# Software-pipelining the small-table lookup: broadcasts issued ahead across tiles, one squared-difference buffer, split table load, and a rebalanced step schedule over the tensor, scalar and vector engines

A Trainium2 kernel in raw Bass, reviewed for correctness before it was run.

## The reference

~~~python
import numpy as np
import jax
import jax.numpy as jnp
def _softmax(x, axis=-1):
    return jax.nn.softmax(x, axis=axis)
def _gelu(x):
    return jax.nn.gelu(x, approximate=True)
def _silu(x):
    return jax.nn.silu(x)
def _sigmoid(x):
    return jax.nn.sigmoid(x)
def _layernorm(x, axis=-1, eps=1e-05):
    m = jnp.mean(x, axis=axis, keepdims=True)
    v = jnp.var(x, axis=axis, keepdims=True)
    return (x - m) / jnp.sqrt(v + eps)
def _scatter_add(tgt, idx, src, axis=0):
    return tgt.at[idx].add(src)
def _segment_sum(src, seg, n):
    return jax.ops.segment_sum(src, seg, n)
kernel_name = 'mk_dlrm_tower_d1_rec_r8_f0e18f'
def setup_inputs(seed: int=0):
    np.random.seed(seed)
    _w = jnp.asarray
    def _rec_inputs():
        import jax
        import jax.numpy as jnp
        _tk = jax.random.key(seed)
        dense_ctx = jax.random.normal(jax.random.fold_in(_tk, 190), (512, 16), jnp.float32)
        ids = jnp.stack([jax.random.randint(jax.random.fold_in(_tk, 200 + f), (512,), 0, v, jnp.int32) for f, v in enumerate([1250, 125000, 125000, 125000, 12500, 125000, 1000, 1250, 125000, 1000, 1000, 125000, 1250, 1250, 1250, 125000, 1000, 1000, 12500, 125000, 125000, 1250, 1250, 12500, 1250, 12500, 1000, 1000, 1000, 1250, 1250, 125000, 1250, 1250, 12500, 12500, 125000, 125000, 1250, 1000, 125000, 12500, 1000, 12500, 1000, 125000, 12500, 1250, 1250, 12500])], axis=1)
        tbl_0 = 0.05 * jax.random.normal(jax.random.fold_in(_tk, 500 + 0), (1250, 16), jnp.float32)
        tbl_1 = 0.05 * jax.random.normal(jax.random.fold_in(_tk, 500 + 1), (125000, 16), jnp.float32)
        tbl_2 = 0.05 * jax.random.normal(jax.random.fold_in(_tk, 500 + 2), (125000, 16), jnp.float32)
        tbl_3 = 0.05 * jax.random.normal(jax.random.fold_in(_tk, 500 + 3), (125000, 16), jnp.float32)
        tbl_4 = 0.05 * jax.random.normal(jax.random.fold_in(_tk, 500 + 4), (12500, 16), jnp.float32)
        tbl_5 = 0.05 * jax.random.normal(jax.random.fold_in(_tk, 500 + 5), (125000, 16), jnp.float32)
        tbl_6 = 0.05 * jax.random.normal(jax.random.fold_in(_tk, 500 + 6), (1000, 16), jnp.float32)
        tbl_7 = 0.05 * jax.random.normal(jax.random.fold_in(_tk, 500 + 7), (1250, 16), jnp.float32)
        tbl_8 = 0.05 * jax.random.normal(jax.random.fold_in(_tk, 500 + 8), (125000, 16), jnp.float32)
        tbl_9 = 0.05 * jax.random.normal(jax.random.fold_in(_tk, 500 + 9), (1000, 16), jnp.float32)
        tbl_10 = 0.05 * jax.random.normal(jax.random.fold_in(_tk, 500 + 10), (1000, 16), jnp.float32)
        tbl_11 = 0.05 * jax.random.normal(jax.random.fold_in(_tk, 500 + 11), (125000, 16), jnp.float32)
        tbl_12 = 0.05 * jax.random.normal(jax.random.fold_in(_tk, 500 + 12), (1250, 16), jnp.float32)
        tbl_13 = 0.05 * jax.random.normal(jax.random.fold_in(_tk, 500 + 13), (1250, 16), jnp.float32)
        tbl_14 = 0.05 * jax.random.normal(jax.random.fold_in(_tk, 500 + 14), (1250, 16), jnp.float32)
        tbl_15 = 0.05 * jax.random.normal(jax.random.fold_in(_tk, 500 + 15), (125000, 16), jnp.float32)
        tbl_16 = 0.05 * jax.random.normal(jax.random.fold_in(_tk, 500 + 16), (1000, 16), jnp.float32)
        tbl_17 = 0.05 * jax.random.normal(jax.random.fold_in(_tk, 500 + 17), (1000, 16), jnp.float32)
        tbl_18 = 0.05 * jax.random.normal(jax.random.fold_in(_tk, 500 + 18), (12500, 16), jnp.float32)
        tbl_19 = 0.05 * jax.random.normal(jax.random.fold_in(_tk, 500 + 19), (125000, 16), jnp.float32)
        tbl_20 = 0.05 * jax.random.normal(jax.random.fold_in(_tk, 500 + 20), (125000, 16), jnp.float32)
        tbl_21 = 0.05 * jax.random.normal(jax.random.fold_in(_tk, 500 + 21), (1250, 16), jnp.float32)
        tbl_22 = 0.05 * jax.random.normal(jax.random.fold_in(_tk, 500 + 22), (1250, 16), jnp.float32)
        tbl_23 = 0.05 * jax.random.normal(jax.random.fold_in(_tk, 500 + 23), (12500, 16), jnp.float32)
        tbl_24 = 0.05 * jax.random.normal(jax.random.fold_in(_tk, 500 + 24), (1250, 16), jnp.float32)
        tbl_25 = 0.05 * jax.random.normal(jax.random.fold_in(_tk, 500 + 25), (12500, 16), jnp.float32)
        tbl_26 = 0.05 * jax.random.normal(jax.random.fold_in(_tk, 500 + 26), (1000, 16), jnp.float32)
        tbl_27 = 0.05 * jax.random.normal(jax.random.fold_in(_tk, 500 + 27), (1000, 16), jnp.float32)
        tbl_28 = 0.05 * jax.random.normal(jax.random.fold_in(_tk, 500 + 28), (1000, 16), jnp.float32)
        tbl_29 = 0.05 * jax.random.normal(jax.random.fold_in(_tk, 500 + 29), (1250, 16), jnp.float32)
        tbl_30 = 0.05 * jax.random.normal(jax.random.fold_in(_tk, 500 + 30), (1250, 16), jnp.float32)
        tbl_31 = 0.05 * jax.random.normal(jax.random.fold_in(_tk, 500 + 31), (125000, 16), jnp.float32)
        tbl_32 = 0.05 * jax.random.normal(jax.random.fold_in(_tk, 500 + 32), (1250, 16), jnp.float32)
        tbl_33 = 0.05 * jax.random.normal(jax.random.fold_in(_tk, 500 + 33), (1250, 16), jnp.float32)
        tbl_34 = 0.05 * jax.random.normal(jax.random.fold_in(_tk, 500 + 34), (12500, 16), jnp.float32)
        tbl_35 = 0.05 * jax.random.normal(jax.random.fold_in(_tk, 500 + 35), (12500, 16), jnp.float32)
        tbl_36 = 0.05 * jax.random.normal(jax.random.fold_in(_tk, 500 + 36), (125000, 16), jnp.float32)
        tbl_37 = 0.05 * jax.random.normal(jax.random.fold_in(_tk, 500 + 37), (125000, 16), jnp.float32)
        tbl_38 = 0.05 * jax.random.normal(jax.random.fold_in(_tk, 500 + 38), (1250, 16), jnp.float32)
        tbl_39 = 0.05 * jax.random.normal(jax.random.fold_in(_tk, 500 + 39), (1000, 16), jnp.float32)
        tbl_40 = 0.05 * jax.random.normal(jax.random.fold_in(_tk, 500 + 40), (125000, 16), jnp.float32)
        tbl_41 = 0.05 * jax.random.normal(jax.random.fold_in(_tk, 500 + 41), (12500, 16), jnp.float32)
        tbl_42 = 0.05 * jax.random.normal(jax.random.fold_in(_tk, 500 + 42), (1000, 16), jnp.float32)
        tbl_43 = 0.05 * jax.random.normal(jax.random.fold_in(_tk, 500 + 43), (12500, 16), jnp.float32)
        tbl_44 = 0.05 * jax.random.normal(jax.random.fold_in(_tk, 500 + 44), (1000, 16), jnp.float32)
        tbl_45 = 0.05 * jax.random.normal(jax.random.fold_in(_tk, 500 + 45), (125000, 16), jnp.float32)
        tbl_46 = 0.05 * jax.random.normal(jax.random.fold_in(_tk, 500 + 46), (12500, 16), jnp.float32)
        tbl_47 = 0.05 * jax.random.normal(jax.random.fold_in(_tk, 500 + 47), (1250, 16), jnp.float32)
        tbl_48 = 0.05 * jax.random.normal(jax.random.fold_in(_tk, 500 + 48), (1250, 16), jnp.float32)
        tbl_49 = 0.05 * jax.random.normal(jax.random.fold_in(_tk, 500 + 49), (12500, 16), jnp.float32)
        _rk = jax.random.fold_in(_tk, 7)
        W_top1 = 0.0283866 * jax.random.normal(jax.random.fold_in(_tk, 801), (1241, 512), jnp.float32)
        W_top2 = 0.0441942 * jax.random.normal(jax.random.fold_in(_tk, 802), (512, 256), jnp.float32)
        W_top3 = 0.0625 * jax.random.normal(jax.random.fold_in(_tk, 803), (256, 1), jnp.float32)
        b_top1 = jnp.zeros((512,), jnp.float32)
        b_top2 = jnp.zeros((256,), jnp.float32)
        return (dense_ctx, ids, tbl_0, tbl_1, tbl_2, tbl_3, tbl_4, tbl_5, tbl_6, tbl_7, tbl_8, tbl_9, tbl_10, tbl_11, tbl_12, tbl_13, tbl_14, tbl_15, tbl_16, tbl_17, tbl_18, tbl_19, tbl_20, tbl_21, tbl_22, tbl_23, tbl_24, tbl_25, tbl_26, tbl_27, tbl_28, tbl_29, tbl_30, tbl_31, tbl_32, tbl_33, tbl_34, tbl_35, tbl_36, tbl_37, tbl_38, tbl_39, tbl_40, tbl_41, tbl_42, tbl_43, tbl_44, tbl_45, tbl_46, tbl_47, tbl_48, tbl_49, W_top1, b_top1, W_top2, b_top2, W_top3)
    dense_ctx, ids, tbl_0, tbl_1, tbl_2, tbl_3, tbl_4, tbl_5, tbl_6, tbl_7, tbl_8, tbl_9, tbl_10, tbl_11, tbl_12, tbl_13, tbl_14, tbl_15, tbl_16, tbl_17, tbl_18, tbl_19, tbl_20, tbl_21, tbl_22, tbl_23, tbl_24, tbl_25, tbl_26, tbl_27, tbl_28, tbl_29, tbl_30, tbl_31, tbl_32, tbl_33, tbl_34, tbl_35, tbl_36, tbl_37, tbl_38, tbl_39, tbl_40, tbl_41, tbl_42, tbl_43, tbl_44, tbl_45, tbl_46, tbl_47, tbl_48, tbl_49, W_top1, b_top1, W_top2, b_top2, W_top3 = _rec_inputs()
    def _L0_rec_setup():
        import jax, jax.numpy as jnp
        import numpy as np
        _NUM_FIELDS = 50
        _I_IDX, _J_IDX = np.triu_indices(_NUM_FIELDS, k=1)
        key = jax.random.key(seed)
        x = jax.random.normal(key, (2048, _NUM_FIELDS, 16), dtype=jnp.float32)
        return {'x': x}
    _L0_rec_all = _L0_rec_setup()
    _L0_rec_in = {k: v for k, v in _L0_rec_all.items() if k in ()}
    del _L0_rec_all
    return {'dense_ctx': dense_ctx, 'ids': ids, 'tbl_0': tbl_0, 'tbl_1': tbl_1, 'tbl_2': tbl_2, 'tbl_3': tbl_3, 'tbl_4': tbl_4, 'tbl_5': tbl_5, 'tbl_6': tbl_6, 'tbl_7': tbl_7, 'tbl_8': tbl_8, 'tbl_9': tbl_9, 'tbl_10': tbl_10, 'tbl_11': tbl_11, 'tbl_12': tbl_12, 'tbl_13': tbl_13, 'tbl_14': tbl_14, 'tbl_15': tbl_15, 'tbl_16': tbl_16, 'tbl_17': tbl_17, 'tbl_18': tbl_18, 'tbl_19': tbl_19, 'tbl_20': tbl_20, 'tbl_21': tbl_21, 'tbl_22': tbl_22, 'tbl_23': tbl_23, 'tbl_24': tbl_24, 'tbl_25': tbl_25, 'tbl_26': tbl_26, 'tbl_27': tbl_27, 'tbl_28': tbl_28, 'tbl_29': tbl_29, 'tbl_30': tbl_30, 'tbl_31': tbl_31, 'tbl_32': tbl_32, 'tbl_33': tbl_33, 'tbl_34': tbl_34, 'tbl_35': tbl_35, 'tbl_36': tbl_36, 'tbl_37': tbl_37, 'tbl_38': tbl_38, 'tbl_39': tbl_39, 'tbl_40': tbl_40, 'tbl_41': tbl_41, 'tbl_42': tbl_42, 'tbl_43': tbl_43, 'tbl_44': tbl_44, 'tbl_45': tbl_45, 'tbl_46': tbl_46, 'tbl_47': tbl_47, 'tbl_48': tbl_48, 'tbl_49': tbl_49, 'W_top1': W_top1, 'b_top1': b_top1, 'W_top2': W_top2, 'b_top2': b_top2, 'W_top3': W_top3}
def reference(dense_ctx, ids, tbl_0, tbl_1, tbl_2, tbl_3, tbl_4, tbl_5, tbl_6, tbl_7, tbl_8, tbl_9, tbl_10, tbl_11, tbl_12, tbl_13, tbl_14, tbl_15, tbl_16, tbl_17, tbl_18, tbl_19, tbl_20, tbl_21, tbl_22, tbl_23, tbl_24, tbl_25, tbl_26, tbl_27, tbl_28, tbl_29, tbl_30, tbl_31, tbl_32, tbl_33, tbl_34, tbl_35, tbl_36, tbl_37, tbl_38, tbl_39, tbl_40, tbl_41, tbl_42, tbl_43, tbl_44, tbl_45, tbl_46, tbl_47, tbl_48, tbl_49, W_top1, b_top1, W_top2, b_top2, W_top3):
    import jax
    import jax.numpy as jnp
    def _L0_rec_ref(x):
        import jax, jax.numpy as jnp
        import numpy as np
        _NUM_FIELDS = 50
        _I_IDX, _J_IDX = np.triu_indices(_NUM_FIELDS, k=1)
        gram = jnp.einsum('bid,bjd->bij', x, x)
        return gram[:, _I_IDX, _J_IDX]
    e = jnp.stack([tbl_0[ids[:, 0]], tbl_1[ids[:, 1]], tbl_2[ids[:, 2]], tbl_3[ids[:, 3]], tbl_4[ids[:, 4]], tbl_5[ids[:, 5]], tbl_6[ids[:, 6]], tbl_7[ids[:, 7]], tbl_8[ids[:, 8]], tbl_9[ids[:, 9]], tbl_10[ids[:, 10]], tbl_11[ids[:, 11]], tbl_12[ids[:, 12]], tbl_13[ids[:, 13]], tbl_14[ids[:, 14]], tbl_15[ids[:, 15]], tbl_16[ids[:, 16]], tbl_17[ids[:, 17]], tbl_18[ids[:, 18]], tbl_19[ids[:, 19]], tbl_20[ids[:, 20]], tbl_21[ids[:, 21]], tbl_22[ids[:, 22]], tbl_23[ids[:, 23]], tbl_24[ids[:, 24]], tbl_25[ids[:, 25]], tbl_26[ids[:, 26]], tbl_27[ids[:, 27]], tbl_28[ids[:, 28]], tbl_29[ids[:, 29]], tbl_30[ids[:, 30]], tbl_31[ids[:, 31]], tbl_32[ids[:, 32]], tbl_33[ids[:, 33]], tbl_34[ids[:, 34]], tbl_35[ids[:, 35]], tbl_36[ids[:, 36]], tbl_37[ids[:, 37]], tbl_38[ids[:, 38]], tbl_39[ids[:, 39]], tbl_40[ids[:, 40]], tbl_41[ids[:, 41]], tbl_42[ids[:, 42]], tbl_43[ids[:, 43]], tbl_44[ids[:, 44]], tbl_45[ids[:, 45]], tbl_46[ids[:, 46]], tbl_47[ids[:, 47]], tbl_48[ids[:, 48]], tbl_49[ids[:, 49]]], axis=1)
    z = _L0_rec_ref(e)
    z = z.reshape(z.shape[0], -1)
    h = jnp.concatenate([z, dense_ctx], axis=1)
    h = jnp.maximum(h @ W_top1 + b_top1, 0.0)
    h = jnp.maximum(h @ W_top2 + b_top2, 0.0)
    y = h @ W_top3
    return y
_drawn_inputs = setup_inputs
def setup_inputs(seed=0):
    import zlib
    import numpy as np
    out = dict(_drawn_inputs(seed))
    spreads = {'b_top1': (0.0, 0.1), 'b_top2': (0.0, 0.1)}
    factors = {'tbl_0': 5.47,
     'tbl_1': 4.897,
     'tbl_2': 4.37,
     'tbl_3': 4.44,
     'tbl_4': 4.58,
     'tbl_5': 4.837,
     'tbl_6': 4.315,
     'tbl_7': 4.59,
     'tbl_8': 4.895,
     'tbl_9': 4.638,
     'tbl_10': 4.604,
     'tbl_11': 4.541,
     'tbl_12': 4.307,
     'tbl_13': 4.873,
     'tbl_14': 4.717,
     'tbl_15': 4.489,
     'tbl_16': 4.89,
     'tbl_17': 4.095,
     'tbl_18': 4.721,
     'tbl_19': 5.069,
     'tbl_20': 4.494,
     'tbl_21': 4.711,
     'tbl_22': 4.774,
     'tbl_23': 5.031,
     'tbl_24': 4.527,
     'tbl_25': 4.565,
     'tbl_26': 4.634,
     'tbl_27': 5.207,
     'tbl_28': 4.58,
     'tbl_29': 4.836,
     'tbl_30': 4.932,
     'tbl_31': 5.642,
     'tbl_32': 5.038,
     'tbl_33': 4.625,
     'tbl_34': 5.383,
     'tbl_35': 4.492,
     'tbl_36': 4.617,
     'tbl_37': 4.506,
     'tbl_38': 4.659,
     'tbl_39': 4.278,
     'tbl_40': 4.789,
     'tbl_41': 5.145,
     'tbl_42': 4.726,
     'tbl_43': 4.671,
     'tbl_44': 4.854,
     'tbl_45': 4.564,
     'tbl_46': 4.642,
     'tbl_47': 4.179,
     'tbl_48': 4.746,
     'tbl_49': 4.822}
    for name, (base, spread) in spreads.items():
        noise = np.random.default_rng([zlib.crc32(name.encode()), seed]).standard_normal(out[name].shape)
        drawn = base * np.exp(spread * noise) if base else spread * noise
        out[name] = jnp.asarray(drawn.astype(out[name].dtype))
    for name, factor in factors.items():
        out[name] = (out[name] * factor).astype(out[name].dtype)
    return out
~~~

## The kernel before

This version passed the check below.

~~~python
from contextlib import ExitStack
import numpy as np
import concourse.bass as bass
from concourse import mybir
P = 128
B = 512
TILES = B // P
F = 50
D = 16
ROWS = [1250, 125000, 125000, 125000, 12500, 125000, 1000, 1250, 125000, 1000, 1000, 125000, 1250,
        1250, 1250, 125000, 1000, 1000, 12500, 125000, 125000, 1250, 1250, 12500, 1250, 12500, 1000,
        1000, 1000, 1250, 1250, 125000, 1250, 1250, 12500, 12500, 125000, 125000, 1250, 1000, 125000,
        12500, 1000, 12500, 1000, 125000, 12500, 1250, 1250, 12500]
R = 10
SMALL = [f for f in range(F) if ROWS[f] <= R * P]
LARGE = [f for f in range(F) if ROWS[f] > R * P]
SLOTS = SMALL + LARGE
NS = len(SMALL)
NL = len(LARGE)
H1 = 512
H2 = 256
Q = 4
QP = P // Q
HALF = QP // 2
SEG = 64
WIDE = F - 1 - QP
CH = WIDE
JU = HALF // 2
UNITS = 2 * (Q // 2)
BC = 4
SC = 3
LEAD = [0, 5, 5, 6]
NBC = -(-NS // BC)
NSC = -(-NS // SC)
ROUND = 1.5 * 2 ** 23
def field_groups(size):
    return [(a, min(a + size, NS)) for a in range(0, NS, size)]
def build_tower(nc, ids, ids_t, ctx_t, small, w1, w2, b2, w3, ident_in, iota_in, out, *tables):
    f32 = mybir.dt.float32
    bf16 = mybir.dt.bfloat16
    i32 = mybir.dt.int32
    ALU = mybir.AluOpType
    ACT = mybir.ActivationFunctionType
    AX = mybir.AxisListType
    ctx = ExitStack()
    with ctx:
        def sb(name, shape, dt=f32):
            return ctx.enter_context(nc.sbuf_tensor(name, shape, dt))
        def ps(name, shape):
            return ctx.enter_context(nc.psum_tensor(name, shape, f32))
        def sem(name):
            return ctx.enter_context(nc.semaphore(name))
        ids_sb = sb("ids_sb", [P, TILES, F], i32)
        ids_t_sb = sb("ids_t_sb", [NS, B], i32)
        ident = sb("ident", [P, P])
        iota = sb("iota", [P, 2 + R])
        table = sb("table", [P, NS, R * D])
        w1_sb = sb("w1_sb", [P, CH, H1])
        w2_sb = sb("w2_sb", [P, H1 // P, H2])
        b2_sb = sb("b2_sb", [1, H2])
        w3_sb = sb("w3_sb", [P, H2])
        select = sb("select", [NS, NS, P], bf16)
        quot_f = sb("quot_f", [NS, B])
        quot_t = sb("quot_t", [NS, B], bf16)
        quot = sb("quot", [P, TILES, NS])
        rem = sb("rem", [P, TILES, NS])
        mask = sb("mask", [P, TILES, NS, R])
        onehot = sb("onehot", [P, 2, NS, P])
        square = sb("square", [P, 3, BC * P])
        picked = sb("picked", [P, 3, SC, D, R])
        zeros = sb("zeros", [P, D])
        emb = sb("emb", [P, TILES, F, 2 * D])
        cols = sb("cols", [P, 2, QP, F])
        z = sb("z", [P, 2, CH, P])
        ones = sb("ones", [1, P])
        h1 = sb("h1", [P, H1])
        h1t = sb("h1t", [P, H1 // P, P])
        h2w = sb("h2w", [P, H2])
        y = sb("y", [P, TILES])
        gram = ps("gram", [P, Q, 512])
        p1 = ps("p1", [P, H1])
        pt = ps("pt", [P, H1 // P, P])
        psm = ps("psm", [P, 2, 512])
        ids_loaded = sem("ids_loaded")
        ids_t_loaded = sem("ids_t_loaded")
        consts_loaded = sem("consts_loaded")
        tables_loaded = sem("tables_loaded")
        w1_loaded = sem("w1_loaded")
        w2_loaded = sem("w2_loaded")
        ctx_loaded = [sem(f"ctx_loaded{i}") for i in range(2)]
        gathered = [sem(f"gathered{t}") for t in range(TILES)]
        select_ready = sem("select_ready")
        quot_ready = sem("quot_ready")
        z_cleared = sem("z_cleared")
        bcast_made = sem("bcast_made")
        bcast_used = sem("bcast_used")
        onehot_ready = sem("onehot_ready")
        rows_made = sem("rows_made")
        rows_used = sem("rows_used")
        folded = sem("folded")
        zeros_ready = sem("zeros_ready")
        padded = sem("padded")
        z_padded = sem("z_padded")
        cols_ready = sem("cols_ready")
        gram_made = sem("gram_made")
        z_low = sem("z_low")
        z_high = sem("z_high")
        z_used = sem("z_used")
        h1_ready = sem("h1_ready")
        h1t_made = sem("h1t_made")
        h1t_ready = sem("h1t_ready")
        p2_made = sem("p2_made")
        p2_used = sem("p2_used")
        y_ready = sem("y_ready")
        stored = sem("stored")
        act_step = sem("act_step")
        dve_step = sem("dve_step")
        block = ctx.enter_context(nc.Block())
        pt_flat = pt[:].rearrange("p k b -> p (k b)")
        def copy_unit(copy, t, u, h):
            r, qp = divmod(u, Q // 2)
            base = SEG * h
            zt = z[:, t % 2, :, :].rearrange("p c (q j) -> p q j c", q=Q)
            j0 = HALF * h + JU * r
            q = slice(2 * qp, 2 * qp + 2)
            g = gram[:, q, 0:JU * (F - 1)].rearrange("p q (j y) -> p q j y", j=JU)
            copy(zt[0:F, q, j0:j0 + JU, 0:WIDE], g[base:base + F, :, :, QP:QP + WIDE])
            copy(zt[SEG:SEG + QP, q, j0:j0 + JU, 0:QP // 2], g[base:base + QP, :, :, 0:QP:2])
            return copy(zt[SEG + QP:P, q, j0:j0 + JU, 0:QP // 2], g[base:base + QP, :, :, 1:QP:2])
        @block.sync
        def _(sp):
            sp.dma_start(ids_sb[:], ids).then_inc(ids_loaded, 16)
            sp.dma_start(ids_t_sb[:], ids_t).then_inc(ids_t_loaded, 16)
            sp.dma_start(iota[:], iota_in).then_inc(consts_loaded, 16)
            sp.dma_start(ident[:], ident_in).then_inc(consts_loaded, 16)
            sp.dma_start(table[:], small.rearrange("p (s c) -> p s c", s=NS)).then_inc(tables_loaded, 16)
            sp.dma_start(w1_sb[:], w1.rearrange("p (c n) -> p c n", c=CH)).then_inc(w1_loaded, 16)
            sp.dma_start(w2_sb[:], w2.rearrange("(k p) n -> p k n", p=P)).then_inc(w2_loaded, 16)
            sp.dma_start(b2_sb[:], b2).then_inc(w2_loaded, 16)
            sp.dma_start(w3_sb[:], w3.to_broadcast([P, H2])).then_inc(w2_loaded, 16)
            sp.wait_ge(z_cleared, 1)
            for t in range(TILES):
                if t >= 2:
                    sp.wait_ge(z_used, t - 1)
                sp.dma_start(z[SEG:SEG + D, t % 2, CH - 1, :], ctx_t[:, t, :]).then_inc(ctx_loaded[t % 2], 16)
            sp.wait_ge(y_ready, TILES)
            sp.dma_start(out.rearrange("(p t) o -> p (t o)", t=TILES), y[:]).then_inc(stored, 16)
            sp.wait_ge(stored, 16)
        @block.gpsimd
        def _(pool):
            pool.wait_ge(ids_loaded, 16)
            for t in range(TILES):
                for s in range(NS, F):
                    nc.gpsimd.indirect_dma_start(
                        emb[:, t, s, 0:D], None, tables[s - NS],
                        bass.IndirectOffsetOnAxis(ap=ids_sb[:, t, s:s + 1], axis=0),
                    ).then_inc(gathered[t], 16)
        @block.scalar
        def _(act):
            act.wait_ge(consts_loaded, 32)
            nc.scalar.activation(select[:], ident[0:NS, 0:NS].unsqueeze(2).to_broadcast([NS, NS, P]),
                                 ACT.Copy).then_inc(select_ready, 1)
            def onehots(t):
                groups = field_groups(BC)
                for u in range(NBC + 1):
                    if u < NBC:
                        a, b = groups[u]
                        act.wait_ge(bcast_made, NBC * t + u + 1)
                        if NBC * t + u >= 3:
                            act.wait_ge(onehot_ready, NBC * t + u - 2)
                        nc.scalar.activation(square[:, (NBC * t + u) % 3, 0:(b - a) * P], pt_flat[:, 0:(b - a) * P], ACT.Square,
                                             bias=iota[:, 1 + R:2 + R]).then_inc(bcast_used, 1)
                    if u >= 1:
                        a, b = groups[u - 1]
                        if t >= 2 and u == 1:
                            act.wait_ge(rows_made, NSC * (t - 1))
                        act.wait_ge(bcast_used, NBC * t + u)
                        nc.scalar.activation(onehot[:, t % 2, a:b, :],
                                             square[:, (NBC * t + u - 1) % 3, 0:(b - a) * P].rearrange("p (f b) -> p f b", b=P),
                                             ACT.Relu, bias=1.0, scale=-1.0).then_inc(onehot_ready, 1)
                        yield
            def pad(t):
                nc.scalar.copy(emb[:, t, :, D:], zeros[:].unsqueeze(1).to_broadcast([P, F, D])).then_inc(padded, 1)
            def hidden(t):
                act.wait_ge(z_used, t + 1)
                if t >= 1:
                    act.wait_ge(h1t_made, t)
                nc.scalar.activation(h1[:], p1[:], ACT.Relu).then_inc(h1_ready, 1)
                act.wait_ge(h1t_made, t + 1)
                if t >= 1:
                    act.wait_ge(p2_made, t)
                nc.scalar.copy(h1t[:], pt[:]).then_inc(h1t_ready, 1)
            act.wait_ge(zeros_ready, 1)
            for _ in onehots(0):
                pass
            pad(0)
            for zb in range(2):
                nc.scalar.copy(z[QP:SEG, zb, :, :], zeros[QP:SEG].unsqueeze(1).to_broadcast([QP, CH * P // D, D])
                               ).then_inc(z_padded, 1)
            for _ in onehots(1):
                pass
            for t in range(1, TILES):
                pad(t)
            for t in range(TILES):
                if t >= 2:
                    hidden(t - 2)
                units = onehots(t + 2) if t + 2 < TILES else iter(())
                act.wait_ge(z_padded, min(2, t + 1))
                for u in range(UNITS):
                    for _ in range(2):
                        next(units, None)
                    act.wait_ge(gram_made, UNITS * t + u + 1)
                    copy_unit(nc.scalar.copy, t, u, 0).then_inc(z_low, 1)
                for _ in units:
                    pass
            hidden(TILES - 2)
            hidden(TILES - 1)
        @block.vector
        def _(dve):
            steps = [0]
            def step(ins):
                steps[0] += 1
                ins.then_inc(dve_step, 1)
                dve.wait_ge(dve_step, steps[0])
            nc.vector.memset(zeros[:], 0.0).then_inc(zeros_ready, 1)
            nc.vector.memset(ones[:], 1.0)
            step(nc.vector.memset(z[SEG:P, :, CH - 1, :], 0.0))
            nc.vector.memset(z[SEG + QP:SEG + QP + 1, :, CH - 1, :], 1.0).then_inc(z_cleared, 1)
            dve.wait_ge(ids_t_loaded, 16)
            step(nc.vector.tensor_scalar(quot_f[:], ids_t_sb[:], -(R - 1) / 2, 1.0 / R, ALU.add, ALU.mult))
            nc.vector.tensor_scalar(quot_t[:], quot_f[:], ROUND, -ROUND, ALU.add, ALU.add).then_inc(quot_ready, 1)
            dve.wait_ge(ids_loaded, 16)
            step(nc.vector.tensor_scalar(quot[:], ids_sb[:, :, 0:NS], -(R - 1) / 2, 1.0 / R, ALU.add, ALU.mult))
            step(nc.vector.tensor_scalar(quot[:], quot[:], ROUND, -ROUND, ALU.add, ALU.add))
            step(nc.vector.scalar_tensor_tensor(rem[:], quot[:], -float(R), ids_sb[:, :, 0:NS],
                                                ALU.mult, ALU.add))
            dve.wait_ge(consts_loaded, 32)
            for t in range(TILES):
                ins = nc.vector.tensor_tensor(mask[:, t], rem[:, t].unsqueeze(2).to_broadcast([P, NS, R]),
                                              iota[:, 1:1 + R].unsqueeze(1).to_broadcast([P, NS, R]),
                                              ALU.is_equal)
            step(ins)
            def small_tables(t):
                groups = field_groups(SC)
                for u in range(NSC + 1):
                    m = NSC * t + u
                    if u < NSC:
                        a, b = groups[u]
                        k = b - a
                        dve.wait_ge(rows_made, m + 1)
                        if m >= 3:
                            dve.wait_ge(folded, m - 2)
                        nc.vector.tensor_tensor(picked[:, m % 3, 0:k],
                                                psm[:, m % 2, 0:k * R * D].rearrange("p (f r d) -> p f d r", r=R, d=D),
                                                mask[:, t, a:b, :].unsqueeze(2).to_broadcast([P, k, D, R]),
                                                ALU.mult).then_inc(rows_used, 1)
                    if u >= 1:
                        a, b = groups[u - 1]
                        dve.wait_ge(rows_used, m)
                        nc.vector.tensor_reduce(emb[:, t, a:b, 0:D], picked[:, (m - 1) % 3, 0:b - a],
                                                AX.X, ALU.add).then_inc(folded, 1)
                        yield
            def columns(t, a, b):
                return nc.vector.transpose(cols[:, t % 2, :, a:b].rearrange("p j s -> p s j"), emb[:, t, a:b, :])
            def last_layer(t):
                if t == 0:
                    dve.wait_ge(w2_loaded, 48)
                dve.wait_ge(p2_made, t + 1)
                nc.vector.scalar_tensor_tensor(h2w[:], psm[:, 0, 0:H2], 0.0, w3_sb[:], ALU.max, ALU.mult,
                                               accum_out=y[:, t:t + 1]).then_inc(y_ready, 1)
            for t in range(2):
                for _ in small_tables(t):
                    pass
            for t in range(TILES):
                small = small_tables(t + 2) if t + 2 < TILES else iter(())
                if t >= 2:
                    dve.wait_ge(gram_made, UNITS * (t - 1))
                dve.wait_ge(folded, NSC * (t + 1))
                dve.wait_ge(padded, t + 1)
                columns(t, 0, NS)
                dve.wait_ge(gathered[t], 16 * NL)
                columns(t, NS, F).then_inc(cols_ready, 1)
                if t >= 2:
                    last_layer(t - 2)
                dve.wait_ge(z_padded, min(2, t + 1))
                for u in range(UNITS):
                    for _ in range(2):
                        next(small, None)
                    dve.wait_ge(gram_made, UNITS * t + u + 1)
                    copy_unit(nc.vector.tensor_copy, t, u, 1).then_inc(z_high, 1)
                for _ in small:
                    pass
            last_layer(TILES - 2)
            last_layer(TILES - 1)
        @block.tensor
        def _(pe):
            def small_steps(t):
                groups = field_groups(BC)
                sent = 0
                for u, (a, b) in enumerate(field_groups(SC)):
                    while sent < min(NBC, -(-b // BC) + 1):
                        fa, fb = groups[sent]
                        if NBC * t + sent >= 1:
                            pe.wait_ge(bcast_used, NBC * t + sent)
                        for f in range(fa, fb):
                            ins = nc.tensor.matmul(pt[:, f - fa, :], select[:, f, :], quot_t[:, P * t:P * (t + 1)],
                                                   start=True, stop=True)
                        ins.then_inc(bcast_made, 1)
                        sent += 1
                    m = NSC * t + u
                    if m >= 2:
                        pe.wait_ge(rows_used, m - 1)
                    pe.wait_ge(onehot_ready, NBC * t + -(-b // BC))
                    for f in range(a, b):
                        k = ROWS[SLOTS[f]] // R
                        ins = nc.tensor.matmul(psm[:, m % 2, (f - a) * R * D:(f - a + 1) * R * D],
                                               onehot[0:k, t % 2, f, :], table[0:k, f, :],
                                               start=True, stop=True)
                    ins.then_inc(rows_made, 1)
                    yield
            def first_layer(t):
                pe.wait_ge(z_low, UNITS * (t + 1))
                pe.wait_ge(z_high, UNITS * (t + 1))
                pe.wait_ge(ctx_loaded[t % 2], 16 * (t // 2 + 1))
                if t == 0:
                    pe.wait_ge(w1_loaded, 16)
                else:
                    pe.wait_ge(h1_ready, t)
                for c in range(CH):
                    ins = nc.tensor.matmul(p1[:], z[:, t % 2, c, :], w1_sb[:, c, :],
                                           start=(c == 0), stop=(c == CH - 1))
                    if c == CH - 1:
                        ins.then_inc(z_used, 1)
                    yield
            def transpose_hidden(t):
                pe.wait_ge(h1_ready, t + 1)
                if t >= 1:
                    pe.wait_ge(h1t_ready, t)
                else:
                    pe.wait_ge(bcast_used, NBC * TILES)
                for k in range(H1 // P):
                    ins = nc.tensor.transpose(pt[:, k, :], h1[:, P * k:P * (k + 1)], ident[:])
                ins.then_inc(h1t_made, 1)
            def second_layer(t):
                if t == 0:
                    pe.wait_ge(w2_loaded, 48)
                    pe.wait_ge(rows_used, NSC * TILES)
                else:
                    pe.wait_ge(y_ready, t)
                nc.tensor.matmul(psm[:, 0, 0:H2], ones[:], b2_sb[:], start=True, stop=False)
                pe.wait_ge(h1t_ready, t + 1)
                for k in range(H1 // P):
                    ins = nc.tensor.matmul(psm[:, 0, 0:H2], h1t[:, k, :], w2_sb[:, k, :],
                                           start=False, stop=(k == H1 // P - 1))
                ins.then_inc(p2_made, 1)
            def gram_products(t):
                pe.wait_ge(cols_ready, t + 1)
                for u in range(UNITS):
                    r, qp = divmod(u, Q // 2)
                    if UNITS * t + u >= 2:
                        pe.wait_ge(z_low, UNITS * t + u - 1)
                        pe.wait_ge(z_high, UNITS * t + u - 1)
                    for jj in range(JU):
                        j = JU * r + jj
                        for q in (2 * qp, 2 * qp + 1):
                            for h in range(2):
                                e = cols[QP * q:QP * q + D, t % 2, HALF * h + j, :]
                                ins = nc.tensor.matmul(
                                    gram[SEG * h:SEG * h + F, q, jj * (F - 1):(jj + 1) * (F - 1)],
                                    e, e[:, 1:F], start=True, stop=True)
                            if jj == JU - 1 and q % 2:
                                ins.then_inc(gram_made, 1)
                            yield
            GROUPS = UNITS * JU * 2
            def share(steps, n, g):
                for _ in range(n * (g + 1) // GROUPS - n * g // GROUPS):
                    next(steps, None)
            pe.wait_ge(select_ready, 1)
            pe.wait_ge(quot_ready, 1)
            pe.wait_ge(consts_loaded, 32)
            pe.wait_ge(z_cleared, 1)
            pe.wait_ge(tables_loaded, 16)
            for t in range(2):
                for _ in small_steps(t):
                    pass
            for t in range(TILES):
                small = small_steps(t + 2) if t + 2 < TILES else iter(())
                layer = first_layer(t - 1) if t >= 1 else iter(())
                lead = LEAD[t]
                for _ in range(lead):
                    next(layer)
                for g, _ in enumerate(gram_products(t)):
                    if t >= 2 and g == 1:
                        transpose_hidden(t - 2)
                    if t >= 2 and g == 7:
                        second_layer(t - 2)
                    share(small, NSC, g)
                    share(layer, CH - lead, g)
                for _ in small:
                    pass
                for _ in layer:
                    pass
            last = first_layer(TILES - 1)
            next(last)
            transpose_hidden(TILES - 2)
            next(last)
            next(last)
            second_layer(TILES - 2)
            for _ in last:
                pass
            transpose_hidden(TILES - 1)
            second_layer(TILES - 1)
def pair_index(i, j):
    return i * (2 * F - i - 1) // 2 + j - i - 1
def weight_rows():
    pairs = F * (F - 1) // 2
    bias, zero = pairs + D, pairs + D + 1
    rows = np.full((P, CH), zero)
    for yy in range(1, F):
        c, p0 = (yy - QP - 1, 0) if yy > QP else ((yy - 1) // 2, SEG + QP * ((yy - 1) % 2))
        for i in range(yy):
            a, b = sorted((SLOTS[i], SLOTS[yy]))
            rows[p0 + i, c] = pair_index(a, b)
    rows[SEG:SEG + D, CH - 1] = pairs + np.arange(D)
    rows[SEG + QP, CH - 1] = bias
    return rows
def kernel(**inputs):
    import concourse.bacc as bacc
    from concourse.bass_utils import run_bass_kernel_spmd
    a = {k: np.asarray(v) for k, v in inputs.items()}
    w1 = np.concatenate([a["W_top1"], a["b_top1"][None], np.zeros((1, H1), np.float32)])
    ids = a["ids"][:, SLOTS]
    packed = [np.concatenate([a[f"tbl_{f}"].reshape(-1, R * D),
                              np.zeros((P - ROWS[f] // R, R * D), np.float32)]) for f in SMALL]
    arrays = {
        "ids": ids.reshape(P, TILES * F),
        "ids_t": ids[:, :NS].reshape(P, TILES, NS).transpose(2, 1, 0).reshape(NS, B),
        "ctx_t": a["dense_ctx"].reshape(P, TILES, D).transpose(2, 1, 0),
        "small": np.stack(packed, 1).reshape(P, NS * R * D),
        "w1": w1[weight_rows()].reshape(P, CH * H1),
        "w2": a["W_top2"],
        "b2": a["b_top2"][None],
        "w3": a["W_top3"].reshape(1, H2),
        "ident": np.eye(P, dtype=np.float32),
        "iota": np.concatenate([np.arange(P)[:, None], np.tile(np.arange(R), (P, 1)), -np.arange(P)[:, None]], 1).astype(np.float32),
    }
    arrays = {f"in_{name}": np.ascontiguousarray(x) for name, x in arrays.items()}
    nc = bacc.Bacc("TRN2", target_bir_lowering=False, num_devices=1)
    args = []
    for name, x in arrays.items():
        args.append(nc.dram_tensor(name, x.shape, mybir.dt.from_np(x.dtype), kind="ExternalInput").ap())
    out = nc.dram_tensor("y_out", (B, 1), mybir.dt.float32, kind="ExternalOutput").ap()
    tabs = []
    for f in LARGE:
        arrays[f"tbl_{f}"] = x = np.ascontiguousarray(a[f"tbl_{f}"])
        tabs.append(nc.dram_tensor(f"tbl_{f}", x.shape, mybir.dt.from_np(x.dtype), kind="ExternalInput").ap())
    args[0] = args[0].rearrange("p (t f) -> p t f", t=TILES)
    build_tower(nc, *args, out, *tabs)
    return run_bass_kernel_spmd(nc, [arrays], core_ids=[0]).results[0]["y_out"]
~~~

## The change

The change lets the tensor engine send quotient broadcasts up to three groups ahead of the selections that need them, continuing across tile boundaries, so that one-hot rows are ready before the selection matmuls ask for them. `broadcasts_sent` and `selections_sent` give the tensor and scalar engines one shared schedule, and the vector engine now takes its nine selection steps in shares of 2, 2, 2 and 3 per gram unit. The packed small tables load in three parts, each with its own semaphore, so the first selections start before the whole table arrives. The square buffer drops from three slots to one, with a wait on the previous one-hot.

~~~diff
--- before.py
+++ after.py
@@ -1,4 +1,5 @@
+import itertools
 from contextlib import ExitStack
 import numpy as np
 import concourse.bass as bass
 from concourse import mybir
@@ -28,14 +29,23 @@
 JU = HALF // 2
 UNITS = 2 * (Q // 2)
 BC = 4
 SC = 3
+AHEAD = 3
 LEAD = [0, 5, 5, 6]
 NBC = -(-NS // BC)
 NSC = -(-NS // SC)
 ROUND = 1.5 * 2 ** 23
+TABLE_PARTS = [(0, 2 * SC), (2 * SC, 5 * SC), (5 * SC, NS)]
 def field_groups(size):
     return [(a, min(a + size, NS)) for a in range(0, NS, size)]
+def broadcasts_sent(n):
+    if n == 0:
+        return 0
+    t, u = divmod(n - 1, NSC)
+    return min(NBC * TILES, NBC * t + -(-field_groups(SC)[u][1] // BC) + AHEAD)
+def selections_sent(t, u):
+    return min(NSC * TILES, NSC * (t + 2) + NSC * (u + 1) // UNITS)
 def build_tower(nc, ids, ids_t, ctx_t, small, w1, w2, b2, w3, ident_in, iota_in, out, *tables):
     f32 = mybir.dt.float32
     bf16 = mybir.dt.bfloat16
     i32 = mybir.dt.int32
@@ -65,9 +75,9 @@
         quot = sb("quot", [P, TILES, NS])
         rem = sb("rem", [P, TILES, NS])
         mask = sb("mask", [P, TILES, NS, R])
         onehot = sb("onehot", [P, 2, NS, P])
-        square = sb("square", [P, 3, BC * P])
+        square = sb("square", [P, BC * P])
         picked = sb("picked", [P, 3, SC, D, R])
         zeros = sb("zeros", [P, D])
         emb = sb("emb", [P, TILES, F, 2 * D])
         cols = sb("cols", [P, 2, QP, F])
@@ -83,9 +93,9 @@
         psm = ps("psm", [P, 2, 512])
         ids_loaded = sem("ids_loaded")
         ids_t_loaded = sem("ids_t_loaded")
         consts_loaded = sem("consts_loaded")
-        tables_loaded = sem("tables_loaded")
+        tables_loaded = [sem(f"tables_loaded{n}") for n in range(len(TABLE_PARTS))]
         w1_loaded = sem("w1_loaded")
         w2_loaded = sem("w2_loaded")
         ctx_loaded = [sem(f"ctx_loaded{i}") for i in range(2)]
         gathered = [sem(f"gathered{t}") for t in range(TILES)]
@@ -132,9 +142,11 @@
             sp.dma_start(ids_sb[:], ids).then_inc(ids_loaded, 16)
             sp.dma_start(ids_t_sb[:], ids_t).then_inc(ids_t_loaded, 16)
             sp.dma_start(iota[:], iota_in).then_inc(consts_loaded, 16)
             sp.dma_start(ident[:], ident_in).then_inc(consts_loaded, 16)
-            sp.dma_start(table[:], small.rearrange("p (s c) -> p s c", s=NS)).then_inc(tables_loaded, 16)
+            for n, (a, b) in enumerate(TABLE_PARTS):
+                sp.dma_start(table[:, a:b, :], small.rearrange("p (s c) -> p s c", s=NS)[:, a:b, :]
+                             ).then_inc(tables_loaded[n], 16)
             sp.dma_start(w1_sb[:], w1.rearrange("p (c n) -> p c n", c=CH)).then_inc(w1_loaded, 16)
             sp.dma_start(w2_sb[:], w2.rearrange("(k p) n -> p k n", p=P)).then_inc(w2_loaded, 16)
             sp.dma_start(b2_sb[:], b2).then_inc(w2_loaded, 16)
             sp.dma_start(w3_sb[:], w3.to_broadcast([P, H2])).then_inc(w2_loaded, 16)
@@ -161,25 +173,22 @@
             nc.scalar.activation(select[:], ident[0:NS, 0:NS].unsqueeze(2).to_broadcast([NS, NS, P]),
                                  ACT.Copy).then_inc(select_ready, 1)
             def onehots(t):
                 groups = field_groups(BC)
-                for u in range(NBC + 1):
-                    if u < NBC:
-                        a, b = groups[u]
-                        act.wait_ge(bcast_made, NBC * t + u + 1)
-                        if NBC * t + u >= 3:
-                            act.wait_ge(onehot_ready, NBC * t + u - 2)
-                        nc.scalar.activation(square[:, (NBC * t + u) % 3, 0:(b - a) * P], pt_flat[:, 0:(b - a) * P], ACT.Square,
-                                             bias=iota[:, 1 + R:2 + R]).then_inc(bcast_used, 1)
-                    if u >= 1:
-                        a, b = groups[u - 1]
-                        if t >= 2 and u == 1:
-                            act.wait_ge(rows_made, NSC * (t - 1))
-                        act.wait_ge(bcast_used, NBC * t + u)
-                        nc.scalar.activation(onehot[:, t % 2, a:b, :],
-                                             square[:, (NBC * t + u - 1) % 3, 0:(b - a) * P].rearrange("p (f b) -> p f b", b=P),
-                                             ACT.Relu, bias=1.0, scale=-1.0).then_inc(onehot_ready, 1)
-                        yield
+                for u, (a, b) in enumerate(groups):
+                    n = NBC * t + u
+                    act.wait_ge(bcast_made, n + 1)
+                    if n >= 1:
+                        act.wait_ge(onehot_ready, n)
+                    nc.scalar.activation(square[:, 0:(b - a) * P], pt_flat[:, 0:(b - a) * P], ACT.Square,
+                                         bias=iota[:, 1 + R:2 + R]).then_inc(bcast_used, 1)
+                    if t >= 2 and u == 0:
+                        act.wait_ge(rows_made, NSC * (t - 1))
+                    act.wait_ge(bcast_used, n + 1)
+                    nc.scalar.activation(onehot[:, t % 2, a:b, :],
+                                         square[:, 0:(b - a) * P].rearrange("p (f b) -> p f b", b=P),
+                                         ACT.Relu, bias=1.0, scale=-1.0).then_inc(onehot_ready, 1)
+                    yield
             def pad(t):
                 nc.scalar.copy(emb[:, t, :, D:], zeros[:].unsqueeze(1).to_broadcast([P, F, D])).then_inc(padded, 1)
             def hidden(t):
                 act.wait_ge(z_used, t + 1)
@@ -189,31 +198,29 @@
                 act.wait_ge(h1t_made, t + 1)
                 if t >= 1:
                     act.wait_ge(p2_made, t)
                 nc.scalar.copy(h1t[:], pt[:]).then_inc(h1t_ready, 1)
+            units = itertools.chain.from_iterable(onehots(t) for t in range(TILES))
             act.wait_ge(zeros_ready, 1)
-            for _ in onehots(0):
-                pass
-            pad(0)
-            for zb in range(2):
-                nc.scalar.copy(z[QP:SEG, zb, :, :], zeros[QP:SEG].unsqueeze(1).to_broadcast([QP, CH * P // D, D])
-                               ).then_inc(z_padded, 1)
-            for _ in onehots(1):
-                pass
-            for t in range(1, TILES):
+            for _ in range(NBC):
+                next(units)
+            for t in range(TILES):
                 pad(t)
+                if t < 2:
+                    nc.scalar.copy(z[QP:SEG, t, :, :], zeros[QP:SEG].unsqueeze(1).to_broadcast([QP, CH * P // D, D])
+                                   ).then_inc(z_padded, 1)
+            for _ in range(broadcasts_sent(2 * NSC) - NBC):
+                next(units)
             for t in range(TILES):
                 if t >= 2:
                     hidden(t - 2)
-                units = onehots(t + 2) if t + 2 < TILES else iter(())
                 act.wait_ge(z_padded, min(2, t + 1))
                 for u in range(UNITS):
-                    for _ in range(2):
-                        next(units, None)
+                    before = selections_sent(t, u - 1) if u else selections_sent(t - 1, UNITS - 1)
+                    for _ in range(broadcasts_sent(selections_sent(t, u)) - broadcasts_sent(before)):
+                        next(units)
                     act.wait_ge(gram_made, UNITS * t + u + 1)
                     copy_unit(nc.scalar.copy, t, u, 0).then_inc(z_low, 1)
-                for _ in units:
-                    pass
             hidden(TILES - 2)
             hidden(TILES - 1)
         @block.vector
         def _(dve):
@@ -239,28 +246,31 @@
                 ins = nc.vector.tensor_tensor(mask[:, t], rem[:, t].unsqueeze(2).to_broadcast([P, NS, R]),
                                               iota[:, 1:1 + R].unsqueeze(1).to_broadcast([P, NS, R]),
                                               ALU.is_equal)
             step(ins)
+            def fold(t, u):
+                m = NSC * t + u
+                a, b = field_groups(SC)[u]
+                dve.wait_ge(rows_used, m + 1)
+                nc.vector.tensor_reduce(emb[:, t, a:b, 0:D], picked[:, m % 3, 0:b - a], AX.X,
+                                        ALU.add).then_inc(folded, 1)
             def small_tables(t):
                 groups = field_groups(SC)
-                for u in range(NSC + 1):
+                for u in range(NSC):
                     m = NSC * t + u
-                    if u < NSC:
-                        a, b = groups[u]
-                        k = b - a
-                        dve.wait_ge(rows_made, m + 1)
-                        if m >= 3:
-                            dve.wait_ge(folded, m - 2)
-                        nc.vector.tensor_tensor(picked[:, m % 3, 0:k],
-                                                psm[:, m % 2, 0:k * R * D].rearrange("p (f r d) -> p f d r", r=R, d=D),
-                                                mask[:, t, a:b, :].unsqueeze(2).to_broadcast([P, k, D, R]),
-                                                ALU.mult).then_inc(rows_used, 1)
+                    a, b = groups[u]
+                    k = b - a
+                    dve.wait_ge(rows_made, m + 1)
+                    if m >= 3:
+                        dve.wait_ge(folded, m - 2)
+                    nc.vector.tensor_tensor(picked[:, m % 3, 0:k],
+                                            psm[:, m % 2, 0:k * R * D].rearrange("p (f r d) -> p f d r", r=R, d=D),
+                                            mask[:, t, a:b, :].unsqueeze(2).to_broadcast([P, k, D, R]),
+                                            ALU.mult).then_inc(rows_used, 1)
                     if u >= 1:
-                        a, b = groups[u - 1]
-                        dve.wait_ge(rows_used, m)
-                        nc.vector.tensor_reduce(emb[:, t, a:b, 0:D], picked[:, (m - 1) % 3, 0:b - a],
-                                                AX.X, ALU.add).then_inc(folded, 1)
-                        yield
+                        fold(t, u - 1)
+                    yield
+                fold(t, NSC - 1)
             def columns(t, a, b):
                 return nc.vector.transpose(cols[:, t % 2, :, a:b].rearrange("p j s -> p s j"), emb[:, t, a:b, :])
             def last_layer(t):
                 if t == 0:
@@ -283,9 +293,9 @@
                 if t >= 2:
                     last_layer(t - 2)
                 dve.wait_ge(z_padded, min(2, t + 1))
                 for u in range(UNITS):
-                    for _ in range(2):
+                    for _ in range(NSC * (u + 1) // UNITS - NSC * u // UNITS):
                         next(small, None)
                     dve.wait_ge(gram_made, UNITS * t + u + 1)
                     copy_unit(nc.vector.tensor_copy, t, u, 1).then_inc(z_high, 1)
                 for _ in small:
@@ -293,25 +303,31 @@
             last_layer(TILES - 2)
             last_layer(TILES - 1)
         @block.tensor
         def _(pe):
+            def broadcast_steps():
+                for n in range(NBC * TILES):
+                    t = n // NBC
+                    a, b = field_groups(BC)[n % NBC]
+                    if n >= 1:
+                        pe.wait_ge(bcast_used, n)
+                    for f in range(a, b):
+                        ins = nc.tensor.matmul(pt[:, f - a, :], select[:, f, :], quot_t[:, P * t:P * (t + 1)],
+                                               start=True, stop=True)
+                    ins.then_inc(bcast_made, 1)
+                    yield
+            broadcasts = broadcast_steps()
             def small_steps(t):
-                groups = field_groups(BC)
-                sent = 0
                 for u, (a, b) in enumerate(field_groups(SC)):
-                    while sent < min(NBC, -(-b // BC) + 1):
-                        fa, fb = groups[sent]
-                        if NBC * t + sent >= 1:
-                            pe.wait_ge(bcast_used, NBC * t + sent)
-                        for f in range(fa, fb):
-                            ins = nc.tensor.matmul(pt[:, f - fa, :], select[:, f, :], quot_t[:, P * t:P * (t + 1)],
-                                                   start=True, stop=True)
-                        ins.then_inc(bcast_made, 1)
-                        sent += 1
                     m = NSC * t + u
+                    for _ in range(broadcasts_sent(m + 1) - broadcasts_sent(m)):
+                        next(broadcasts)
                     if m >= 2:
                         pe.wait_ge(rows_used, m - 1)
                     pe.wait_ge(onehot_ready, NBC * t + -(-b // BC))
+                    for n, part in enumerate(TABLE_PARTS):
+                        if t == 0 and a == part[0]:
+                            pe.wait_ge(tables_loaded[n], 16)
                     for f in range(a, b):
                         k = ROWS[SLOTS[f]] // R
                         ins = nc.tensor.matmul(psm[:, m % 2, (f - a) * R * D:(f - a + 1) * R * D],
                                                onehot[0:k, t % 2, f, :], table[0:k, f, :],
@@ -378,9 +394,8 @@
             pe.wait_ge(select_ready, 1)
             pe.wait_ge(quot_ready, 1)
             pe.wait_ge(consts_loaded, 32)
             pe.wait_ge(z_cleared, 1)
-            pe.wait_ge(tables_loaded, 16)
             for t in range(2):
                 for _ in small_steps(t):
                     pass
             for t in range(TILES):
~~~

## The check

The check is the build for the chip, then a run in the instruction-level simulator with its race detector on. The run must end, and the outputs must be finite and agree with the reference within bounds. The ways it can end:

A. it passes
B. a data race: two accesses to the same memory (SBUF, PSUM or DRAM) that nothing orders, a PSUM bank conflict among them
C. a semaphore race: a wait that different increments can meet, or an increment or clear that is not ordered with a wait and can change what the wait sees
D. deadlock or hang: instructions wait on each other for ever, whether the build finds the cycle, the simulator stops, or the run times out
E. NaN or inf turns up in an output or on the way
F. wrong values: finite, but they differ from the reference by more than the check allows
G. a read of memory that was never written or still holds another tile's data, or an access out of bounds
H. the build refuses the kernel: no space, an operand or instruction that the hardware rules do not allow, or a check of the builder such as low-precision accumulation
I. the chip stops the program with an error

## The review, before the run

Constants: NS = 26, NL = 24, NBC = 7, NSC = 9, UNITS = 4, GROUPS = 64.

**Schedule agreement (most risk: deadlock).**
- `broadcasts_sent` at n = 1..9 is 4, 5, 6, 6, 7, 8, 9, 9, 10. At n = 18 it is 17, at n = 27 it is 24, and from n = 32 on it is 28. It never falls.
- The tensor engine therefore calls `next(broadcasts)` exactly 28 times on a generator with 28 yields.
- The scalar engine runs 7 units, then 17 - 7 = 10. The gram loops add 2, 1, 2, 2 for tile 0 and 2, 1, 1, 0 for tile 1. That totals 28, so no bare `next(units)` runs dry.

**Interleaving with gram units.**
- `share(small, NSC, g)` fires at g = 7, 14, 21, 28, 35, 42, 49, 56, 63. `gram_made` rises at g = 15, 31, 47, 63.
- The tensor engine has thus issued 2, 4, 6 and 8 selections before each `gram_made`. The scalar and vector engines consume 2, 4, 6 and 9 before waiting for it.
- The one mismatch is u = 3. The ninth selection follows the g = 63 matmul. It waits only on `bcast_used`, `rows_used` and `onehot_ready`, none of which needs the copy of unit 3.
- The next demand for that copy is `first_layer(t)` or the next tile's unit 1, both later in tensor order. There is no cycle.

**One-hot buffer crossing tiles.**
- Tile 2's first group (n = 14) now goes out in step m = 14 of the prologue and overwrites `onehot[:, 0]`. `act.wait_ge(rows_made, NSC * (t - 1))` asks for 9, met at m = 8.
- Tile 3's first group (n = 21) goes out at m = 23 and needs 18, met by the end of the prologue.
- These waits protect the reused buffer and are already satisfiable when reached.

**`square`, single slot.**
- The next write waits `act.wait_ge(onehot_ready, n)`, so the Relu of n - 1 has finished reading.
- The Relu waits `act.wait_ge(bcast_used, n + 1)`, so the write has landed.

**`pt` bank.**
- Broadcast n waits `pe.wait_ge(bcast_used, n)`.
- `transpose_hidden(0)` waits for 28, which the scalar engine reaches in tile 1 before `hidden(0)`.

**`psm` and `picked`.**
- Selection m waits `rows_used` m - 1, so its bank has been read. `second_layer(0)` waits for 36.
- Product m waits `folded` m - 2, so fold m - 3 has released its slot.
- `fold` waits `rows_used` m + 1. That explicit wait matters, because the Trainium skill's page "VectorE: DVE Perf Modes" says the pipeline drain does not make a same-engine read-after-write safe.
- The generator now yields nine times and runs the last fold on exhaustion. `for _ in small: pass` guarantees it, and `dve.wait_ge(folded, NSC * (t + 1))` still guards `columns`.

**Table load.**
- Parts are (0, 6), (6, 15), (15, 26). Selection groups start at 0, 3, 6, ..., so `a == part[0]` hits each part exactly at its first use in tile 0.
- The tensor engine keeps program order, so later reads are covered. The parts are disjoint and complete.
- One semaphore per transfer avoids the shared-count trap described on the skill's page "DMA: Bandwidth & Descriptors".

**Pads.** `z_padded` still rises once for buffer 0 and then once for buffer 1, matching `min(2, t + 1)`. `padded` rises in tile order. Pad columns `D:` never overlap folds or gathers, which write `0:D`.

**Prologue.** Broadcast 8 (step m = 6) waits for square 7, which follows the pads. The pads need only `zeros_ready`, so this is delay and not a block.

**Space, shapes, numerics.**
- SBUF use shrinks and PSUM stays at 4 + 1 + 1 + 2 = 8 banks.
- Two more semaphores stay within the 256 on the core, of which some are reserved.
- Operand shapes, matmul flags and arithmetic are unchanged, and every byte read is written first.

The place that deserves least trust is the triple schedule at u = 3, where consumers run one selection beyond what precedes `gram_made`. Worked through, it closes.

Chances: A 93%, B 2%, C 1%, D 2%, E 0.3%, F 0.7%, G 0.4%, H 0.5%, I 0.1%.
Forecast: A

## The result

The version passed the check.

## An earlier try

An earlier version of this change deadlocked:

~~~text
DeadlockException: Deadlock detected!
simulate(): machine quiescent with 5 timeline(s) still parked — deadlock:
  core 0 I-1293: parked on SemWait { wait: SyncWait { sync_type: semaphore, id: 128, ant_name: Some("z_low"), wait_mode: sem_ge_imm, wait_value: Some(4), wait_reg: None }, receive_overhead_ns: 12 }
  core 0 I-1915: parked on SemWait { wait: SyncWait { sync_type: semaphore, id: 96, ant_name: Some("barrier_Pool_Activation_PE_DVE_SP_gather"), wait_mode: sem_ge_imm, wait_value: Some(4), wait_reg: None }, receive_overhead_ns: 8 }
  core 0 I-510: parked on SemWait { wait: SyncWait { sync_type: semaphore, id: 117, ant_name: Some("bcast_made"), wait_mode: sem_ge_imm, wait_value: Some(25), wait_reg: None }, receive_overhead_ns: 4 }
  core 0 I-67: parked on SemWait { wait: SyncWait { sync_type: semaphore, id: 130, ant_name: Some("z_used"), wait_mode: sem_ge_imm, wait_value: Some(1), wait_reg: None }, receive_overhead_ns: 0 }
  core 0 I-791: parked on SemWait { wait: SyncWait { sync_type: semaphore, id: 120, ant_name: Some("rows_made"), wait_mode: sem_ge_imm, wait_value: Some(28), wait_reg: None }, receive_overhead_ns: 11 }
  Core 0: PE waits for ACT, ACT waits for PE.
[cut]
~~~

From that version to this one:

~~~diff
--- before.py
+++ after.py
@@ -38,6 +38,13 @@
 TABLE_PARTS = [(0, 2 * SC), (2 * SC, 5 * SC), (5 * SC, NS)]
 def field_groups(size):
     return [(a, min(a + size, NS)) for a in range(0, NS, size)]
+def broadcasts_sent(n):
+    if n == 0:
+        return 0
+    t, u = divmod(n - 1, NSC)
+    return min(NBC * TILES, NBC * t + -(-field_groups(SC)[u][1] // BC) + AHEAD)
+def selections_sent(t, u):
+    return min(NSC * TILES, NSC * (t + 2) + NSC * (u + 1) // UNITS)
 def build_tower(nc, ids, ids_t, ctx_t, small, w1, w2, b2, w3, ident_in, iota_in, out, *tables):
     f32 = mybir.dt.float32
     bf16 = mybir.dt.bfloat16
@@ -201,15 +208,16 @@
                 if t < 2:
                     nc.scalar.copy(z[QP:SEG, t, :, :], zeros[QP:SEG].unsqueeze(1).to_broadcast([QP, CH * P // D, D])
                                    ).then_inc(z_padded, 1)
-            for _ in range(NBC + AHEAD):
+            for _ in range(broadcasts_sent(2 * NSC) - NBC):
                 next(units)
             for t in range(TILES):
                 if t >= 2:
                     hidden(t - 2)
                 act.wait_ge(z_padded, min(2, t + 1))
                 for u in range(UNITS):
-                    for _ in range(2):
-                        next(units, None)
+                    before = selections_sent(t, u - 1) if u else selections_sent(t - 1, UNITS - 1)
+                    for _ in range(broadcasts_sent(selections_sent(t, u)) - broadcasts_sent(before)):
+                        next(units)
                     act.wait_ge(gram_made, UNITS * t + u + 1)
                     copy_unit(nc.scalar.copy, t, u, 0).then_inc(z_low, 1)
             hidden(TILES - 2)
@@ -308,13 +316,11 @@
                     ins.then_inc(bcast_made, 1)
                     yield
             broadcasts = broadcast_steps()
-            sent = [0]
             def small_steps(t):
                 for u, (a, b) in enumerate(field_groups(SC)):
-                    for _ in range(NBC * t + -(-b // BC) + AHEAD - sent[0]):
-                        next(broadcasts, None)
-                        sent[0] += 1
                     m = NSC * t + u
+                    for _ in range(broadcasts_sent(m + 1) - broadcasts_sent(m)):
+                        next(broadcasts)
                     if m >= 2:
                         pe.wait_ge(rows_used, m - 1)
                     pe.wait_ge(onehot_ready, NBC * t + -(-b // BC))
~~~

## Which parts matter

Each of these was run through the same check:

- the change without its part at lines 87 to 181 (from `tables_loaded = sem("tables_loaded")`) of the kernel before: was refused by the build ("IndexError: too many indices for AP: access pattern is 2-dimensional, but 3 were indexed /   line 474, in kernel: build_tower(nc, *args, out, *tabs) /   line 168, in build_tower: @block.scalar")
- the change without its part at lines 243 to 287 (from `def small_tables(t):`) of the kernel before: passed the check

## Why

**The shared schedule is what holds, and the earlier try shows it.** In that version the tensor engine sent broadcasts by its own rule, and the scalar engine took a flat two units per gram unit. With 26 small fields there are 7 broadcast groups and 9 selection steps per tile.

- The scalar prologue ran 7 + `NBC + AHEAD` = 17 units. The tensor engine had also sent 17, from 7 + 7 + 3.
- In tile 0 the tensor engine runs `small_steps(2)`. Its last step brings the total to 14 + 7 + 3 = 24.
- The scalar engine took 2, 2, 2, 2 in tile 0, so before the copy of unit 3 it wanted 25.

**The cycle in code order.**
- On the scalar engine, the wait for `bcast_made` 25 stands before tile 0's fourth `copy_unit`, whose increment makes `z_low` 4.
- On the tensor engine, tile 1 first takes its lead of 5 from `first_layer(0)`, which opens with `pe.wait_ge(z_low, UNITS * (t + 1))`, that is 4. Broadcast 25 belongs to the first step of `small_steps(3)`, drawn later inside that tile's gram loop.
- Each engine therefore stood before the increment the other needed. The report shows both values and says "PE waits for ACT, ACT waits for PE."
- The `rows_made` 28 wait is the vector engine's first selection of tile 3, and `z_used` 1 is the sync engine's third context load. Both follow from the cycle.

**What this version does instead.** Both engines call `broadcasts_sent`, and the scalar engine calls it on `selections_sent(t, u)`. Per gram unit it takes 2, 1, 2, 2 in tile 0 and 2, 1, 1, 0 in tile 1. The running totals are 19, 20, 22, 24 and then 26, 27, 28, 28.

The tensor engine reaches the first three totals of each tile before the matching `gram_made`. It sends the last broadcast of tile 0's gram loop (the 24th) with the ninth selection, after the gram matmuls at g = 63. That selection step waits on `bcast_used`, `rows_used` and `onehot_ready`, never on the copy of unit 3, and it precedes `first_layer(0)`. One extra unit there would restore the cycle. The old totals also came to 28, so the sum alone proves nothing.

**Single `square` slot.** The next write is held by `act.wait_ge(onehot_ready, n)` and the read by `act.wait_ge(bcast_used, n + 1)`. Without the first, no wait would order a Square's write after the previous Relu's read of the same bytes (not run).

**One-hot reuse across tiles.** Tile 2's first Relu now runs in the prologue and overwrites `onehot[:, 0]`. `act.wait_ge(rows_made, NSC * (t - 1))` asks for 9. The tensor engine makes that value at m = 8 and sends broadcast index 14 only at m = 14, so the wait is both sufficient and reachable.

**Split table load.** The parts start at 0, 6 and 15, all multiples of `SC`, so `a == part[0]` fires for each. A boundary off that grid would skip its wait (not run).

**Parts left out.** Without the vector engine's rearrangement the kernel passed, so its new shares are not needed for correctness. The older order asked for up to 3, 5, 7 and 9 selections in all by the four units in turn, and those also arrive without that unit's copy being waited on.

Without the part that holds the scalar `onehots` rewrite, the build refused. `square` was already two-dimensional, and the old code indexes it with three. That shows only that shape and indexing must change together.

**Not settled.** No run removed a single wait, and none tried another `AHEAD`. Whether the change saves time is not shown.

## On a chip

The one-hot needs Square and Relu to give exactly 1 on a match and 0 elsewhere, and a simulator pass does not show that the chip's tables do so. The Trainium skill's page "ScalarE: Activation LUTs" gives both functions a budget of 1 ULP, and this change leaves that arithmetic as it was. Nothing shown measures the speed on a chip.

## The review in hindsight

The forecast was right. The deciding step was to place the selections against the gram matmuls: "The tensor engine has thus issued 2, 4, 6 and 8 selections before each `gram_made`", followed by the check that the ninth waits on nothing the copy of unit 3 provides. That is the very place where the earlier try closed its cycle.

One step is left implicit. For broadcasts the review lists the scalar counts and then says "That totals 28, so no bare `next(units)` runs dry." The total rules out an exhausted generator, but not a deadlock. The code of the earlier version also adds up to 28, and it hung, because it wanted 25 where 24 had been sent. The review does compare running counts in selections, 2, 4, 6 and 9; it does not turn them into the broadcast totals 19, 20, 22, 24 and set these beside what the tensor engine sends by the same points. Its own values of `broadcasts_sent` lead there, since both engines use the same function.

## What to carry to other kernels

When one engine's work is issued ahead of another's, compare running totals at every wait between them; matching grand totals did not stop the earlier version from hanging. Derive both engines' counts from one function rather than from a formula on one side and a fixed share on the other. When consumption runs past what precedes a wait, look for where the missing increment stands in the producer's code and what the producer waits for first. When a buffer loses a dimension, change every index into it in the same step.
